# A change to a kernel

A Trainium2 kernel in Tile for eight cores. Each change is traced through the code before it is run; then its result is given, and at the end why.

## The inputs

From the reference program:

~~~python
kernel_name = 'mk_macaron_d1_jaxref_r8_a7ddfe'
_drawn_inputs = setup_float32
def setup_float32(seed: int=0):
    np.random.seed(seed)
    _w = jnp.asarray
    def _L0_attn_setup():
        import jax, jax.numpy as jnp
        import numpy as np
        H = 32
        DN = 128
        DR = 64
        DV = 128
        DQ = DN + DR
        HID = 512
        NEG_INF = -1e+30
        key = jax.random.key(0)
        k0, k1, k2, k3 = jax.random.split(key, 4)
        B, S = (4, 128)
        hidden_states = jax.random.normal(k0, (B, S, HID), dtype=jnp.float32)
        wq = jax.random.normal(k1, (HID, H * DQ), dtype=jnp.float32) * 0.02
        wkv = jax.random.normal(k2, (HID, H * (DN + DV) + DR), dtype=jnp.float32) * 0.02
        wo = jax.random.normal(k3, (H * DV, HID), dtype=jnp.float32) * 0.02
        return {'hidden_states': hidden_states, 'wq': wq, 'wkv': wkv, 'wo': wo}
    _L0_attn_in = _L0_attn_setup()
    def _L0_ffn_setup():
        import jax, jax.numpy as jnp
        import numpy as np
        BATCH, SEQ, D = (2, 256, 512)
        K, TOPK, RANK = (64, 16, 16)
        ALPHA = 32.0
        SCALING = ALPHA / RANK
        key = jax.random.key(0)
        k1, k2, k3, k4 = jax.random.split(key, 4)
        x = jax.random.normal(k1, (BATCH, SEQ, D), dtype=jnp.float32)
        A = jax.random.normal(k2, (K, RANK, D), dtype=jnp.float32) * 0.02
        B = jax.random.normal(k3, (K, D, RANK), dtype=jnp.float32) * 0.02
        Wr = jax.random.normal(k4, (K, D), dtype=jnp.float32) * 0.02
        return {'x': x, 'A': A, 'B': B, 'Wr': Wr}
    _L0_ffn_in = _L0_ffn_setup()
    _d = {'L0_attn_hidden_states': _L0_attn_in['hidden_states'], 'L0_attn_wq': _L0_attn_in['wq'], 'L0_attn_wkv': _L0_attn_in['wkv'], 'L0_attn_wo': _L0_attn_in['wo'], 'L0_ffn_A': _L0_ffn_in['A'], 'L0_ffn_B': _L0_ffn_in['B'], 'L0_ffn_Wr': _L0_ffn_in['Wr']}
    _x0 = _d['L0_attn_hidden_states']
    _d['L0_attn_hidden_states'] = jax.random.normal(jax.random.fold_in(jax.random.key(0), 1), (4, 256, 512), dtype=_x0.dtype)
    del _x0
    return _d
def setup_float32(seed=0):
    import zlib
    import numpy as np
    out = dict(_drawn_inputs(seed))
    spreads = {}
    factors = {'L0_attn_wq': 4.189, 'L0_ffn_A': 2.73, 'L0_ffn_Wr': 2.896}
    for name, (base, spread) in spreads.items():
        noise = np.random.default_rng([zlib.crc32(name.encode()), seed]).standard_normal(out[name].shape)
        drawn = base * np.exp(spread * noise) if base else spread * noise
        out[name] = jnp.asarray(drawn.astype(out[name].dtype))
    for name, factor in factors.items():
        out[name] = (out[name] * factor).astype(out[name].dtype)
    return out
def setup_inputs():
    return {k: jnp.asarray(v).astype(jnp.bfloat16) for k, v in setup_float32(0).items()}
~~~

## The kernel

This version passes the check below.

~~~python
from concourse import mybir, bass
from concourse.libnrt import PhysicalAddress, get_dma_mask_from_physical, logical_to_physical_core_id
BF = mybir.dt.bfloat16
F32 = mybir.dt.float32
AF = mybir.ActivationFunctionType
ALU = mybir.AluOpType
ENG = mybir.EngineType
NEG = -3.0e38
BIG = 1.0e30
H = 16
def input_shard_spec():
    return {
        "L0_attn_hidden_states": (("core_a", "core_b"), "hbm", None),
        "L0_attn_wq": (None, "hbm"),
        "L0_attn_wo": ("hbm", None),
    }
def _phys(arm, rank):
    return logical_to_physical_core_id(arm.logical - arm.logical % 8 + rank, arm.node_id_4, trn_type="TRN2")
def _peer(arm, rank):
    ph = _phys(arm, rank)
    return PhysicalAddress.from_phys(ph, node_id=arm.node_id_4), get_dma_mask_from_physical(arm.pa.phys, ph)
def _engines_to(arm, src, dst):
    return bin(get_dma_mask_from_physical(_phys(arm, src), _phys(arm, dst))).count("1")
def kernel(tc, ins, outs):
    nc = tc.nc
    out = outs[0]
    x_d = ins["L0_attn_hidden_states"]
    wq_d = ins["L0_attn_wq"]
    wkv_d = ins["L0_attn_wkv"]
    wo_d = ins["L0_attn_wo"]
    a_d = ins["L0_ffn_A"]
    b_d = ins["L0_ffn_B"]
    wr_d = ins["L0_ffn_Wr"]
    with tc.sbuf_pool(name="const", bufs=1) as cp, tc.sbuf_pool(name="work", bufs=3) as wp, tc.psum_pool(name="ps", bufs=1) as pa:
        x_sb = cp.tile([128, 512], BF, name="x_sb")
        x1 = cp.tile([128, 512], F32, name="x1")
        x2 = cp.tile([128, 512], F32, name="x2")
        a_sb = cp.tile([128, 8, 512], BF, name="a_sb")
        at = cp.tile([128, 8, 4, 128], BF, name="at")
        b_raw = cp.tile([128, 256, 16], BF, name="b_raw")
        b2 = cp.tile([128, 8, 512], BF, name="b2")
        wr_sb = cp.tile([64, 512], BF, name="wr_sb")
        wrT = cp.tile([128, 4, 64], BF, name="wrT")
        wq = cp.tile([128, 4, H, 192], BF, name="wq")
        wk = cp.tile([128, 4, H * 128], BF, name="wk")
        wv = cp.tile([128, 4, H * 128], BF, name="wv")
        wo = cp.tile([128, H, 512], BF, name="wo")
        ident = cp.tile([128, 128], BF, name="ident")
        mask = cp.tile([128, 384], F32, name="mask")
        epst = cp.tile([128, 1], F32, name="epst")
        xnT = cp.tile([128, 2, 4, 128], BF, name="xnT")
        attnT = cp.tile([128, H, 256], BF, name="attnT")
        part = cp.tile([128, 512], BF, name="part")
        recv = cp.tile([128, 512], BF, name="recv")
        gath = cp.tile([128, 2, 8, 256], BF, name="gath")
        nc.sync.dma_start(out=x_sb[:], in_=x_d.rearrange("o t d -> (o t) d"))
        nc.scalar.dma_start(out=wr_sb[:], in_=wr_d[:, :])
        a_v = a_d.rearrange("k (rh rr) d -> rh k rr d", rh=2)
        for rh in range(2):
            nc.sync.dma_start(out=a_sb[64 * rh:64 * rh + 64], in_=a_v[rh])
        b_v = b_d.rearrange("k (dh d) r -> dh k (d r)", dh=2)
        for dh in range(2):
            nc.sync.dma_start(out=b_raw[64 * dh:64 * dh + 64].rearrange("p d r -> p (d r)"), in_=b_v[dh])
        par_sp = nc.sync.snap(nc.sync.partition_id() % 2)
        par_act = nc.scalar.snap(nc.scalar.partition_id() % 2)
        par_dve = nc.vector.snap(nc.vector.partition_id() % 2)
        wq_v = wq_d.rearrange("(c p) (h e) -> p c h e", p=128, e=192)
        wkv_v = wkv_d.rearrange("(c p) e -> p c e", p=128)
        wo_v = wo_d.rearrange("(h p) e -> p h e", p=128)
        for g in range(4):
            hs = slice(4 * g, 4 * g + 4)
            nc.sync.dma_start(out=wq[:, :, hs, :], in_=wq_v[:, :, hs, :])
            nc.sync.dma_start(out=wk[:, :, 512 * g:512 * g + 512], in_=wkv_v[:, :, bass.ds(par_sp * 2048 + 512 * g, 512)])
            nc.sync.dma_start(out=wv[:, :, 512 * g:512 * g + 512], in_=wkv_v[:, :, bass.ds(par_sp * 2048 + (4096 + 512 * g), 512)])
            nc.sync.dma_start(out=wo[:, hs, :], in_=wo_v[:, hs, :])
        nc.gpsimd.memset(ident[:], 0.0)
        nc.gpsimd.affine_select(out=ident[:], in_=ident[:], compare_op=ALU.not_equal, fill=1.0, base=0,
                                pattern=[[-1, 128]], channel_multiplier=1)
        nc.vector.memset(epst[:], 1e-5)
        nc.scalar.preload_act_table_set("natural_log_exp_and_others")
        nc.gpsimd.memset(gath[:], 0.0)
        nc.gpsimd.memset(mask[:], 0.0)
        for o in (0, 256):
            nc.gpsimd.affine_select(out=mask[:, o:o + 128], in_=mask[:, o:o + 128], compare_op=ALU.is_ge, fill=BIG,
                                    base=0, pattern=[[-1, 128]], channel_multiplier=1)
        def layernorm(dst, src):
            st = wp.tile([128, 6], F32, name="ln_st")
            mv = wp.tile([128, 2], F32, name="ln_mv")
            rs = wp.tile([128, 1], F32, name="ln_rs")
            nc.vector.bn_stats(st[:], src)
            nc.vector.bn_aggr(mv[:], st[:])
            nc.scalar.activation(rs[:], mv[:, 1:2], AF.Ln, bias=epst[:])
            nc.scalar.activation(rs[:], rs[:], AF.Exp, scale=-0.5)
            nc.vector.tensor_scalar(dst, src, mv[:, 0:1], rs[:], op0=ALU.subtract, op1=ALU.mult)
        def transpose_tok(dst, src, copy):
            ps = pa.tile([128, 4, 128], BF, name="ps_x", tag="tr")
            for c in range(4):
                nc.tensor.transpose(ps[:, c, :], src[:, 128 * c:128 * c + 128], ident[:])
            copy(dst, ps[:])
        def route(x_in):
            xn = wp.tile([128, 512], BF, name="xn")
            xt = wp.tile([128, 4, 128], BF, name="xt")
            layernorm(xn[:], x_in)
            transpose_tok(xt[:], xn, nc.vector.tensor_copy)
            pss = pa.tile([128, 64], F32, name="ps_sc", tag="sc", bufs=2)
            for c in range(4):
                nc.tensor.matmul(pss[:], xt[:, c, :], wrT[:, c, :], start=c == 0, stop=c == 3)
            m1 = wp.tile([128, 8], F32, name="m1")
            m2 = wp.tile([128, 8], F32, name="m2")
            s1 = wp.tile([128, 64], F32, name="s1")
            s2 = wp.tile([128, 64], F32, name="s2")
            nm = wp.tile([128, 1], F32, name="nm")
            e = wp.tile([128, 64], F32, name="e")
            g = wp.tile([128, 2, 64], BF, name="g")
            sm = wp.tile([128, 1], F32, name="sm")
            rs = wp.tile([128, 1], F32, name="rs")
            nc.vector.max(m1[:], pss[:])
            nc.vector.tensor_scalar(nm[:], m1[:, 0:1], -1.0, None, op0=ALU.mult)
            nc.vector.match_replace(s1[:], m1[:], pss[:], NEG)
            nc.scalar.activation(e[:], pss[:], AF.Exp, bias=nm[:])
            nc.vector.max(m2[:], s1[:])
            nc.vector.match_replace(s2[:], m2[:], s1[:], NEG)
            nc.vector.scalar_tensor_tensor(g[:, 0, :], s2[:], NEG, e[:], op0=ALU.is_le, op1=ALU.mult, accum_out=sm[:])
            nc.vector.tensor_copy(g[:, 1, :], g[:, 0, :])
            nc.vector.reciprocal(rs[:], sm[:])
            return xt, g, rs
        def gates_T(g):
            psg = pa.tile([128, 128], BF, name="ps_g", tag="acc")
            nc.tensor.transpose(psg[:], g[:].rearrange("p a b -> p (a b)"), ident[:])
            gt = wp.tile([128, 128], BF, name="gt")
            nc.scalar.copy(gt[:], psg[:])
            return gt
        def hidden(xt, gt):
            hg = wp.tile([128, 8, 128], BF, name="hg")
            for q in range(2):
                psh = pa.tile([128, 4, 128], F32, name="ps_h", tag="mm", bufs=2)
                for r in range(4):
                    for c in range(4):
                        nc.tensor.matmul(psh[:, r, :], at[:, 4 * q + r, c, :], xt[:, c, :], start=c == 0, stop=c == 3)
                nc.vector.tensor_tensor(hg[:, 4 * q:4 * q + 4, :], psh[:], gt[:, None, :].broadcast_to([128, 4, 128]), op=ALU.mult)
            return hg
        with tc.collective(replica_groups=[list(range(8))], shared_outs=[xnT[:], recv[:], gath[:]], sems=4) as cc:
            ps = pa.tile([128, 4, 64], BF, name="ps_wr", tag="tr")
            for c in range(4):
                nc.tensor.transpose(ps[:, c, :], wr_sb[:, 128 * c:128 * c + 128], ident[0:64, 0:64])
            nc.vector.tensor_copy(wrT[:], ps[:])
            xt, g, rs = route(x_sb[:])
            for r in range(0, 8, 2):
                ps = pa.tile([128, 2, 4, 128], BF, name="ps_a", tag=("tr", "acc")[r // 2 % 2])
                for rr in range(2):
                    for c in range(4):
                        nc.tensor.transpose(ps[:, rr, c, :], a_sb[:, r + rr, 128 * c:128 * c + 128], ident[:])
                (nc.vector.tensor_copy if r % 4 else nc.scalar.copy)(at[:, r:r + 2], ps[:])
            gt = gates_T(g)
            hg = hidden(xt, gt)
            for r in range(0, 8, 2):
                for dh in range(2):
                    psb = pa.tile([128, 2, 256], F32, name="ps_b", tag=("mm", "sc")[dh], bufs=2)
                    dp = slice(64 * dh, 64 * dh + 64)
                    for rr in range(2):
                        for rh in range(2):
                            nc.tensor.matmul(psb[64 * rh:64 * rh + 64, rr, :], ident[dp, dp], b_raw[dp, :, 8 * rh + r + rr],
                                             start=True, stop=True)
                    (nc.vector.tensor_copy if dh else nc.scalar.copy)(b2[:, r:r + 2, 256 * dh:256 * dh + 256], psb[:])
            pso = pa.tile([128, 512], F32, name="ps_o", tag="mm", bufs=2)
            for r in range(8):
                nc.tensor.matmul(pso[:], hg[:, r, :], b2[:, r, :], start=r == 0, stop=r == 7)
            nc.vector.scalar_tensor_tensor(x1[:], pso[:], rs[:], x_sb[:], op0=ALU.mult, op1=ALU.add)
            xn = wp.tile([128, 512], BF, name="xn")
            layernorm(xn[:], x1[:])
            transpose_tok(xnT[:, bass.ds(par_act, 1), :, :], xn, nc.scalar.copy)
            for arm in tc.SwitchCoreId([ENG.Pool], n=512):
                r = arm.logical % 8
                pe, msk = _peer(arm, r ^ 1)
                cc.remote_dma(xnT[:, r & 1], xnT[:, r & 1], remote_sem=cc.sems[0], pid=pe.pnc,
                              routing_id=pe.rid, dma_engine_mask=msk)
            cc.wait_inc(cc.sems[0], 16, acquire=[xnT[:]])
            pswo = pa.tile([128, 2, 512], F32, name="pswo")
            qT, kT, vT, psV, pn_of, pT_of = {}, {}, {}, {}, {}, {}
            def proj_q(p):
                qT[p] = wp.tile([128, 2, 256], BF, name="qT")
                ps = pa.tile([128, 2, 256], F32, name="ps_q", tag="mm", bufs=2)
                for hh in range(2):
                    for c in range(4):
                        nc.tensor.matmul(ps[:, hh, :], wq[:, c, 2 * p + hh, 0:128], xnT[:, :, c, :], start=c == 0, stop=c == 3)
                nc.scalar.activation(qT[p][:], ps[:], AF.Copy, scale=-(192.0 ** -0.5))
            def proj_k(p):
                kT[p] = wp.tile([128, 2, 256], BF, name="kT")
                ps = pa.tile([128, 2, 256], F32, name="ps_k", tag="mm", bufs=2)
                for hh in range(2):
                    h = 2 * p + hh
                    for c in range(4):
                        nc.tensor.matmul(ps[:, hh, :], wk[:, c, 128 * h:128 * h + 128], xnT[:, :, c, :], start=c == 0, stop=c == 3)
                nc.scalar.copy(kT[p][:], ps[:])
            def proj_v(q, t, part_):
                if part_ == 0:
                    vT[q, t] = wp.tile([128, 512], BF, name=f"v{t}", bufs=2)
                    psV[t] = pa.tile([128, 512], F32, name="ps_v", tag="mm", bufs=2)
                for c in (0, 1) if part_ == 0 else (2, 3):
                    nc.tensor.matmul(psV[t][:], xnT[:, t, c, :], wv[:, c, 512 * q:512 * q + 512], start=c == 0, stop=c == 3)
                if part_:
                    nc.scalar.copy(vT[q, t][:], psV[t][:])
            QS = (slice(0, 128), slice(128, 384))
            def scores(h):
                p, hh = divmod(h, 2)
                pss = pa.tile([128, 384], F32, name="ps_s", tag="sc", bufs=2)
                nc.tensor.matmul(pss[:, 0:128], qT[p][:, hh, 0:128], kT[p][:, hh, 0:128], start=True, stop=True)
                nc.tensor.matmul(pss[:, 128:384], qT[p][:, hh, 128:256], kT[p][:, hh, :], start=True, stop=True)
                mn = wp.tile([128, 2], F32, name="mn")
                su = wp.tile([128, 2], F32, name="su")
                ri = wp.tile([128, 2], F32, name="ri")
                pr = wp.tile([128, 384], BF, name="pr")
                pn = pn_of[h] = wp.tile([128, 384], BF, name="pn")
                for qi, sl in enumerate(QS):
                    nc.vector.tensor_tensor_reduce(pss[:, sl], pss[:, sl], mask[:, sl], 1.0, 3.0e38,
                                                   op0=ALU.add, op1=ALU.min, accum_out=mn[:, qi:qi + 1])
                for qi, sl in enumerate(QS):
                    nc.scalar.activation(pr[:, sl], pss[:, sl], AF.Exp, bias=mn[:, qi:qi + 1], scale=-1.0,
                                         accum_out=su[:, qi:qi + 1])
                nc.vector.reciprocal(ri[:], su[:])
                for qi, sl in enumerate(QS):
                    nc.vector.tensor_scalar(pn[:, sl], pr[:, sl], ri[:, qi:qi + 1], None, op0=ALU.mult)
            def transp(h):
                pst = pa.tile([128, 384], BF, name="ps_t", tag="tr")
                for b in range(3):
                    nc.tensor.transpose(pst[:, 128 * b:128 * b + 128], pn_of[h][:, 128 * b:128 * b + 128], ident[:])
                pT_of[h] = wp.tile([128, 384], BF, name="pT")
                nc.vector.tensor_copy(pT_of[h][:], pst[:])
            def pv(h):
                q, hv = h // 4, (h % 4) * 128
                psa = pa.tile([128, 256], F32, name="ps_at", tag="acc")
                nc.tensor.matmul(psa[:], vT[q, 0][:, hv:hv + 128], pT_of[h][:, 0:256], start=True, stop=False)
                nc.tensor.matmul(psa[:, 128:256], vT[q, 1][:, hv:hv + 128], pT_of[h][:, 256:384], start=False, stop=True)
                nc.vector.tensor_copy(attnT[:, h, :], psa[:])
            def wo_mm(h):
                for t in range(2):
                    nc.tensor.matmul(pswo[:, t, :], attnT[:, h, 128 * t:128 * t + 128], wo[:, h, :], start=h == 0, stop=h == H - 1)
            with tc.manual_schedule(engines={ENG.PE}):
                proj_q(0)
                proj_k(0)
                scores(0)
                proj_v(0, 0, 0)
                proj_v(0, 0, 1)
                scores(1)
                proj_v(0, 1, 0)
                proj_v(0, 1, 1)
                proj_q(1)
                proj_k(1)
                for i in range(H):
                    if i + 2 < H:
                        scores(i + 2)
                    transp(i)
                    p = i // 2 + 2
                    if p < H // 2:
                        (proj_k if i % 2 else proj_q)(p)
                    pv(i)
                    if i // 4 < 3:
                        proj_v(i // 4 + 1, i % 4 // 2, i % 2)
                    if i:
                        wo_mm(i - 1)
                wo_mm(H - 1)
            own = wp.tile([128, 512], F32, name="own")
            nc.scalar.copy(part[:], pswo[:, bass.ds(1 - par_act, 1), :])
            nc.vector.tensor_tensor(own[:], x1[:], pswo[:, bass.ds(par_dve, 1), :], op=ALU.add)
            for arm in tc.SwitchCoreId([ENG.Pool], n=512):
                pe, msk = _peer(arm, arm.logical % 8 ^ 1)
                cc.remote_dma(recv[:], part[:], remote_sem=cc.sems[1], pid=pe.pnc, routing_id=pe.rid, dma_engine_mask=msk)
            cc.wait_inc(cc.sems[1], 16, acquire=[recv[:]])
            nc.vector.tensor_tensor(x2[:], own[:], recv[:], op=ALU.add)
            xt, g, rs = route(x2[:])
            gt = gates_T(g)
            hg = hidden(xt, gt)
            out_v = out.rearrange("b (t p) d -> p (b t) d", p=128)
            for hf in range(2):
                cs = slice(256 * hf, 256 * hf + 256)
                pso = pa.tile([128, 256], F32, name="ps_o", tag="mm", bufs=2)
                for r in range(8):
                    nc.tensor.matmul(pso[:], hg[:, r, :], b2[:, r, cs], start=r == 0, stop=r == 7)
                nc.vector.scalar_tensor_tensor(gath[:, hf, 0, :], pso[:], rs[:], x2[:, cs], op0=ALU.mult, op1=ALU.add)
            for hf in range(2):
                for arm in tc.SwitchCoreId([ENG.Pool], n=512):
                    r = arm.logical % 8
                    if r:
                        pe, msk = _peer(arm, 0)
                        cc.remote_dma(gath[:, hf, r, :], gath[:, hf, 0, :], remote_sem=cc.sems[2 + hf], pid=pe.pnc,
                                      routing_id=pe.rid, dma_engine_mask=msk)
                    else:
                        cc.wait_inc(cc.sems[2 + hf], sum(_engines_to(arm, q, 0) for q in range(1, 8)), acquire=[gath[:, hf]])
            for hf in range(2):
                nc.sync.dma_start(out=out_v[:, :, 256 * hf:256 * hf + 256], in_=gath[:, hf])
~~~

## The check

Each version is built for the chip and then run in the instruction-level simulator with its race detector on. The run must end, and the outputs must be finite and agree with the reference within bounds. A version can fail by a data race, a semaphore race, a deadlock, NaN or inf, wrong values, a read of memory that it has not written, or a refusal by the build. The simulator fills memory that was never written with NaN and refuses most reads of bytes that still belong to an earlier tile. Tile gives a tile its slot at its first write; tiles of one tag take their slots in the order in which the code first writes them, while other ready work may be reordered; a deadlock over slots is found when the kernel is built.

## Change 1, to the kernel above

~~~diff
--- before.py
+++ after.py
@@ -10,9 +10,11 @@
 H = 16
 def input_shard_spec():
     return {
-        "L0_attn_hidden_states": (("core_a", "core_b"), "hbm", None),
+        "L0_attn_hidden_states": (("core_a", "core_b"), None, None),
         "L0_attn_wq": (None, "hbm"),
         "L0_attn_wo": ("hbm", None),
+        "L0_ffn_A": (None, "hbm", None),
+        "L0_ffn_B": (None, None, "hbm"),
     }
 def _phys(arm, rank):
     return logical_to_physical_core_id(arm.logical - arm.logical % 8 + rank, arm.node_id_4, trn_type="TRN2")
@@ -31,14 +33,15 @@
     a_d = ins["L0_ffn_A"]
     b_d = ins["L0_ffn_B"]
     wr_d = ins["L0_ffn_Wr"]
+    NB = 512 * 8 - 4
     with tc.sbuf_pool(name="const", bufs=1) as cp, tc.sbuf_pool(name="work", bufs=3) as wp, tc.psum_pool(name="ps", bufs=1) as pa:
-        x_sb = cp.tile([128, 512], BF, name="x_sb")
-        x1 = cp.tile([128, 512], F32, name="x1")
+        x_sb = cp.tile([128, 2, 512], BF, name="x_sb")
+        xo = cp.tile([128, 2, 512], F32, name="xo")
+        x1 = cp.tile([128, 2, 512], F32, name="x1")
         x2 = cp.tile([128, 512], F32, name="x2")
-        a_sb = cp.tile([128, 8, 512], BF, name="a_sb")
-        at = cp.tile([128, 8, 4, 128], BF, name="at")
-        b_raw = cp.tile([128, 256, 16], BF, name="b_raw")
-        b2 = cp.tile([128, 8, 512], BF, name="b2")
+        a_sb = cp.tile([128, 4, 512], BF, name="a_sb")
+        at = [cp.tile([128, 4, 4, 128], BF, name=f"at{i}") for i in range(2)]
+        bt = [cp.tile([128, 512 * 8], BF, name=f"bt{i}") for i in range(2)]
         wr_sb = cp.tile([64, 512], BF, name="wr_sb")
         wrT = cp.tile([128, 4, 64], BF, name="wrT")
         wq = cp.tile([128, 4, H, 192], BF, name="wq")
@@ -48,41 +51,43 @@
         ident = cp.tile([128, 128], BF, name="ident")
         mask = cp.tile([128, 384], F32, name="mask")
         epst = cp.tile([128, 1], F32, name="epst")
+        scr = cp.tile([1, 1], BF, name="scr")
         xnT = cp.tile([128, 2, 4, 128], BF, name="xnT")
-        attnT = cp.tile([128, H, 256], BF, name="attnT")
+        attnT = [cp.tile([128, 256], BF, name=f"attnT{h}") for h in range(H)]
+        part1 = [cp.tile([128, 512], BF, name=f"part1_{i}") for i in range(2)]
+        recv1 = [cp.tile([128, 512], BF, name=f"recv1_{i}") for i in range(2)]
         part = cp.tile([128, 512], BF, name="part")
         recv = cp.tile([128, 512], BF, name="recv")
         gath = cp.tile([128, 2, 8, 256], BF, name="gath")
-        nc.sync.dma_start(out=x_sb[:], in_=x_d.rearrange("o t d -> (o t) d"))
+        x_v = x_d.rearrange("o (t p) d -> p (o t) d", p=128)
+        nc.sync.dma_start(out=x_sb[:, 0], in_=x_v[:, 0])
+        nc.scalar.dma_start(out=x_sb[:, 1], in_=x_v[:, 1])
         nc.scalar.dma_start(out=wr_sb[:], in_=wr_d[:, :])
         a_v = a_d.rearrange("k (rh rr) d -> rh k rr d", rh=2)
         for rh in range(2):
             nc.sync.dma_start(out=a_sb[64 * rh:64 * rh + 64], in_=a_v[rh])
-        b_v = b_d.rearrange("k (dh d) r -> dh k (d r)", dh=2)
-        for dh in range(2):
-            nc.sync.dma_start(out=b_raw[64 * dh:64 * dh + 64].rearrange("p d r -> p (d r)"), in_=b_v[dh])
+        b_v = b_d.rearrange("k d r -> k (d r)")
+        for rh in range(2):
+            nc.sync.dma_start(out=bt[0][64 * rh:64 * rh + 64, 0:NB], in_=b_v[:, 4 * rh:4 * rh + NB])
         par_sp = nc.sync.snap(nc.sync.partition_id() % 2)
-        par_act = nc.scalar.snap(nc.scalar.partition_id() % 2)
+        par_pe = nc.tensor.snap(nc.tensor.partition_id() % 2)
         par_dve = nc.vector.snap(nc.vector.partition_id() % 2)
         wq_v = wq_d.rearrange("(c p) (h e) -> p c h e", p=128, e=192)
         wkv_v = wkv_d.rearrange("(c p) e -> p c e", p=128)
         wo_v = wo_d.rearrange("(h p) e -> p h e", p=128)
-        for g in range(4):
+        def load(g, what):
             hs = slice(4 * g, 4 * g + 4)
-            nc.sync.dma_start(out=wq[:, :, hs, :], in_=wq_v[:, :, hs, :])
-            nc.sync.dma_start(out=wk[:, :, 512 * g:512 * g + 512], in_=wkv_v[:, :, bass.ds(par_sp * 2048 + 512 * g, 512)])
-            nc.sync.dma_start(out=wv[:, :, 512 * g:512 * g + 512], in_=wkv_v[:, :, bass.ds(par_sp * 2048 + (4096 + 512 * g), 512)])
-            nc.sync.dma_start(out=wo[:, hs, :], in_=wo_v[:, hs, :])
-        nc.gpsimd.memset(ident[:], 0.0)
-        nc.gpsimd.affine_select(out=ident[:], in_=ident[:], compare_op=ALU.not_equal, fill=1.0, base=0,
-                                pattern=[[-1, 128]], channel_multiplier=1)
-        nc.vector.memset(epst[:], 1e-5)
-        nc.scalar.preload_act_table_set("natural_log_exp_and_others")
-        nc.gpsimd.memset(gath[:], 0.0)
-        nc.gpsimd.memset(mask[:], 0.0)
-        for o in (0, 256):
-            nc.gpsimd.affine_select(out=mask[:, o:o + 128], in_=mask[:, o:o + 128], compare_op=ALU.is_ge, fill=BIG,
-                                    base=0, pattern=[[-1, 128]], channel_multiplier=1)
+            cs = slice(512 * g, 512 * g + 512)
+            if what == "v":
+                nc.sync.dma_start(out=wv[:, :, cs], in_=wkv_v[:, :, bass.ds(par_sp * 2048 + (4096 + 512 * g), 512)])
+            elif what == "q":
+                nc.sync.dma_start(out=wq[:, :, hs, :], in_=wq_v[:, :, hs, :])
+            elif what == "k":
+                nc.sync.dma_start(out=wk[:, :, cs], in_=wkv_v[:, :, bass.ds(par_sp * 2048 + 512 * g, 512)])
+            else:
+                nc.sync.dma_start(out=wo[:, hs, :], in_=wo_v[:, hs, :])
+        for what in "vqk":
+            load(0, what)
         def layernorm(dst, src):
             st = wp.tile([128, 6], F32, name="ln_st")
             mv = wp.tile([128, 2], F32, name="ln_mv")
@@ -92,19 +97,12 @@
             nc.scalar.activation(rs[:], mv[:, 1:2], AF.Ln, bias=epst[:])
             nc.scalar.activation(rs[:], rs[:], AF.Exp, scale=-0.5)
             nc.vector.tensor_scalar(dst, src, mv[:, 0:1], rs[:], op0=ALU.subtract, op1=ALU.mult)
-        def transpose_tok(dst, src, copy):
-            ps = pa.tile([128, 4, 128], BF, name="ps_x", tag="tr")
+        def transpose_tok(dst, src, copy, tag="tr"):
+            ps = pa.tile([128, 4, 128], BF, name="ps_x", tag=tag)
             for c in range(4):
                 nc.tensor.transpose(ps[:, c, :], src[:, 128 * c:128 * c + 128], ident[:])
             copy(dst, ps[:])
-        def route(x_in):
-            xn = wp.tile([128, 512], BF, name="xn")
-            xt = wp.tile([128, 4, 128], BF, name="xt")
-            layernorm(xn[:], x_in)
-            transpose_tok(xt[:], xn, nc.vector.tensor_copy)
-            pss = pa.tile([128, 64], F32, name="ps_sc", tag="sc", bufs=2)
-            for c in range(4):
-                nc.tensor.matmul(pss[:], xt[:, c, :], wrT[:, c, :], start=c == 0, stop=c == 3)
+        def topk(pss):
             m1 = wp.tile([128, 8], F32, name="m1")
             m2 = wp.tile([128, 8], F32, name="m2")
             s1 = wp.tile([128, 64], F32, name="s1")
@@ -114,68 +112,97 @@
             g = wp.tile([128, 2, 64], BF, name="g")
             sm = wp.tile([128, 1], F32, name="sm")
             rs = wp.tile([128, 1], F32, name="rs")
-            nc.vector.max(m1[:], pss[:])
+            nc.vector.max(m1[:], pss)
             nc.vector.tensor_scalar(nm[:], m1[:, 0:1], -1.0, None, op0=ALU.mult)
-            nc.vector.match_replace(s1[:], m1[:], pss[:], NEG)
-            nc.scalar.activation(e[:], pss[:], AF.Exp, bias=nm[:])
+            nc.vector.match_replace(s1[:], m1[:], pss, NEG)
+            nc.scalar.activation(e[:], pss, AF.Exp, bias=nm[:])
             nc.vector.max(m2[:], s1[:])
             nc.vector.match_replace(s2[:], m2[:], s1[:], NEG)
             nc.vector.scalar_tensor_tensor(g[:, 0, :], s2[:], NEG, e[:], op0=ALU.is_le, op1=ALU.mult, accum_out=sm[:])
             nc.vector.tensor_copy(g[:, 1, :], g[:, 0, :])
             nc.vector.reciprocal(rs[:], sm[:])
-            return xt, g, rs
-        def gates_T(g):
-            psg = pa.tile([128, 128], BF, name="ps_g", tag="acc")
-            nc.tensor.transpose(psg[:], g[:].rearrange("p a b -> p (a b)"), ident[:])
-            gt = wp.tile([128, 128], BF, name="gt")
-            nc.scalar.copy(gt[:], psg[:])
-            return gt
-        def hidden(xt, gt):
-            hg = wp.tile([128, 8, 128], BF, name="hg")
-            for q in range(2):
-                psh = pa.tile([128, 4, 128], F32, name="ps_h", tag="mm", bufs=2)
-                for r in range(4):
-                    for c in range(4):
-                        nc.tensor.matmul(psh[:, r, :], at[:, 4 * q + r, c, :], xt[:, c, :], start=c == 0, stop=c == 3)
-                nc.vector.tensor_tensor(hg[:, 4 * q:4 * q + 4, :], psh[:], gt[:, None, :].broadcast_to([128, 4, 128]), op=ALU.mult)
-            return hg
-        with tc.collective(replica_groups=[list(range(8))], shared_outs=[xnT[:], recv[:], gath[:]], sems=4) as cc:
-            ps = pa.tile([128, 4, 64], BF, name="ps_wr", tag="tr")
+            return g, rs
+        def router(xt):
+            pss = pa.tile([128, 64], F32, name="ps_sc", tag="sc", bufs=2)
+            for c in range(4):
+                nc.tensor.matmul(pss[:], xt[c], wrT[:, c, :], start=c == 0, stop=c == 3)
+            return pss
+        shared = [recv1[0][:], recv1[1][:], recv[:], gath[:], at[1][:], bt[1][:]]
+        with tc.manual_schedule(engines={ENG.PE, ENG.Pool}), \
+                tc.collective(replica_groups=[list(range(8))], shared_outs=shared, sems=6) as cc:
+            def to_peer(pairs, sem):
+                for arm in tc.SwitchCoreId([ENG.Pool], n=512):
+                    pe, msk = _peer(arm, arm.logical % 8 ^ 1)
+                    for dst, src in pairs:
+                        cc.remote_dma(dst, src, remote_sem=cc.sems[sem], pid=pe.pnc, routing_id=pe.rid, dma_engine_mask=msk)
+                cc.wait_inc(cc.sems[sem], 16 * len(pairs), acquire=[dst for dst, _ in pairs])
+            nc.gpsimd.memset(ident[:], 0.0)
+            nc.gpsimd.affine_select(out=ident[:], in_=ident[:], compare_op=ALU.not_equal, fill=1.0, base=0,
+                                    pattern=[[-1, 128]], channel_multiplier=1)
+            nc.vector.memset(epst[:], 1e-5)
+            nc.scalar.preload_act_table_set("natural_log_exp_and_others")
+            nc.gpsimd.memset(mask[:], 0.0)
+            for o in (0, 256):
+                nc.gpsimd.affine_select(out=mask[:, o:o + 128], in_=mask[:, o:o + 128], compare_op=ALU.is_ge, fill=BIG,
+                                        base=0, pattern=[[-1, 128]], channel_multiplier=1)
+            xt = wp.tile([128, 4, 256], BF, name="xt1", bufs=1)
+            xns = []
+            for t in range(2):
+                xn = wp.tile([128, 512], BF, name="xn")
+                layernorm(xn[:], x_sb[:, t])
+                xns.append(xn)
+            ps = pa.tile([128, 4, 64], BF, name="ps_wr", tag="mm", bufs=2)
             for c in range(4):
                 nc.tensor.transpose(ps[:, c, :], wr_sb[:, 128 * c:128 * c + 128], ident[0:64, 0:64])
-            nc.vector.tensor_copy(wrT[:], ps[:])
-            xt, g, rs = route(x_sb[:])
-            for r in range(0, 8, 2):
+            nc.scalar.copy(wrT[:], ps[:])
+            for t in range(2):
+                transpose_tok(xt[:, :, 128 * t:128 * t + 128], xns[t], nc.scalar.copy, ("tr", "acc")[t])
+            pss = [router([xt[:, c, 128 * t:128 * t + 128] for c in range(4)]) for t in range(2)]
+            grs = [topk(p[:]) for p in pss]
+            for r in range(0, 4, 2):
                 ps = pa.tile([128, 2, 4, 128], BF, name="ps_a", tag=("tr", "acc")[r // 2 % 2])
                 for rr in range(2):
                     for c in range(4):
                         nc.tensor.transpose(ps[:, rr, c, :], a_sb[:, r + rr, 128 * c:128 * c + 128], ident[:])
-                (nc.vector.tensor_copy if r % 4 else nc.scalar.copy)(at[:, r:r + 2], ps[:])
-            gt = gates_T(g)
-            hg = hidden(xt, gt)
-            for r in range(0, 8, 2):
-                for dh in range(2):
-                    psb = pa.tile([128, 2, 256], F32, name="ps_b", tag=("mm", "sc")[dh], bufs=2)
-                    dp = slice(64 * dh, 64 * dh + 64)
-                    for rr in range(2):
-                        for rh in range(2):
-                            nc.tensor.matmul(psb[64 * rh:64 * rh + 64, rr, :], ident[dp, dp], b_raw[dp, :, 8 * rh + r + rr],
-                                             start=True, stop=True)
-                    (nc.vector.tensor_copy if dh else nc.scalar.copy)(b2[:, r:r + 2, 256 * dh:256 * dh + 256], psb[:])
-            pso = pa.tile([128, 512], F32, name="ps_o", tag="mm", bufs=2)
-            for r in range(8):
-                nc.tensor.matmul(pso[:], hg[:, r, :], b2[:, r, :], start=r == 0, stop=r == 7)
-            nc.vector.scalar_tensor_tensor(x1[:], pso[:], rs[:], x_sb[:], op0=ALU.mult, op1=ALU.add)
-            xn = wp.tile([128, 512], BF, name="xn")
-            layernorm(xn[:], x1[:])
-            transpose_tok(xnT[:, bass.ds(par_act, 1), :, :], xn, nc.scalar.copy)
-            for arm in tc.SwitchCoreId([ENG.Pool], n=512):
-                r = arm.logical % 8
-                pe, msk = _peer(arm, r ^ 1)
-                cc.remote_dma(xnT[:, r & 1], xnT[:, r & 1], remote_sem=cc.sems[0], pid=pe.pnc,
-                              routing_id=pe.rid, dma_engine_mask=msk)
-            cc.wait_inc(cc.sems[0], 16, acquire=[xnT[:]])
-            pswo = pa.tile([128, 2, 512], F32, name="pswo")
+                nc.scalar.copy(at[0][:, r:r + 2], ps[:])
+            psh = []
+            for q in range(2):
+                psh.append(pa.tile([128, 2, 256], F32, name="ps_h", tag="mm", bufs=2))
+                for r in range(2):
+                    for c in range(4):
+                        nc.tensor.matmul(psh[q][:, r, :], at[0][:, 2 * q + r, c, :], xt[:, c, :], start=c == 0, stop=c == 3)
+            psg = pa.tile([128, 256], BF, name="ps_g", tag="tr")
+            gt = wp.tile([128, 256], BF, name="gt1", bufs=1)
+            for t in range(2):
+                nc.tensor.transpose(psg[:, 128 * t:128 * t + 128], grs[t][0][:].rearrange("p a b -> p (a b)"), ident[:])
+            nc.scalar.copy(gt[:], psg[:])
+            hg = wp.tile([128, 4, 256], BF, name="hg1", bufs=1)
+            for q in range(2):
+                nc.vector.tensor_tensor(hg[:, 2 * q:2 * q + 2, :], psh[q][:], gt[:, None, :].broadcast_to([128, 2, 256]), op=ALU.mult)
+            b_r = [bt[i][:].rearrange("p (d r) -> p r d", r=8) for i in range(2)]
+            for t in range(2):
+                pso = pa.tile([128, 512], F32, name="ps_o", tag="sc", bufs=2)
+                for r in range(4):
+                    nc.tensor.matmul(pso[:], hg[:, r, 128 * t:128 * t + 128], b_r[0][:, r, :], start=r == 0, stop=r == 3)
+                rs = grs[t][1]
+                nc.scalar.activation(part1[t][:], pso[:], AF.Copy, scale=rs[:])
+                nc.vector.scalar_tensor_tensor(xo[:, t], pso[:], rs[:], x_sb[:, t], op0=ALU.mult, op1=ALU.add)
+                to_peer([(recv1[t][:], part1[t][:])], t)
+            nc.gpsimd.memset(wo[0:1, 0, 0:1], 0.0)
+            load(0, "o")
+            for g in range(1, 4):
+                for what in "qkvo":
+                    load(g, what)
+            nc.gpsimd.memset(gath[:], 0.0)
+            for t in range(2):
+                nc.vector.tensor_tensor(x1[:, t], xo[:, t], recv1[t][:], op=ALU.add)
+                xn = wp.tile([128, 512], BF, name="xn")
+                layernorm(xn[:], x1[:, t])
+                transpose_tok(xnT[:, t], xn, nc.scalar.copy, ("tr", "acc")[t])
+            nc.gpsimd.tensor_copy(scr[:], wo[0:1, H - 1, 0:1])
+            to_peer([(at[1][:], at[0][:]), (bt[1][:, 0:NB], bt[0][:, 0:NB])], 2)
+            ps_peer = pa.tile([128, 512], F32, name="ps_peer")
+            ps_own = pa.tile([128, 512], F32, name="ps_own")
             qT, kT, vT, psV, pn_of, pT_of = {}, {}, {}, {}, {}, {}
             def proj_q(p):
                 qT[p] = wp.tile([128, 2, 256], BF, name="qT")
@@ -231,60 +258,82 @@
                 psa = pa.tile([128, 256], F32, name="ps_at", tag="acc")
                 nc.tensor.matmul(psa[:], vT[q, 0][:, hv:hv + 128], pT_of[h][:, 0:256], start=True, stop=False)
                 nc.tensor.matmul(psa[:, 128:256], vT[q, 1][:, hv:hv + 128], pT_of[h][:, 256:384], start=False, stop=True)
-                nc.vector.tensor_copy(attnT[:, h, :], psa[:])
-            def wo_mm(h):
-                for t in range(2):
-                    nc.tensor.matmul(pswo[:, t, :], attnT[:, h, 128 * t:128 * t + 128], wo[:, h, :], start=h == 0, stop=h == H - 1)
-            with tc.manual_schedule(engines={ENG.PE}):
-                proj_q(0)
-                proj_k(0)
-                scores(0)
-                proj_v(0, 0, 0)
-                proj_v(0, 0, 1)
-                scores(1)
-                proj_v(0, 1, 0)
-                proj_v(0, 1, 1)
-                proj_q(1)
-                proj_k(1)
-                for i in range(H):
-                    if i + 2 < H:
-                        scores(i + 2)
-                    transp(i)
-                    p = i // 2 + 2
-                    if p < H // 2:
-                        (proj_k if i % 2 else proj_q)(p)
-                    pv(i)
-                    if i // 4 < 3:
-                        proj_v(i // 4 + 1, i % 4 // 2, i % 2)
-                    if i:
-                        wo_mm(i - 1)
-                wo_mm(H - 1)
-            own = wp.tile([128, 512], F32, name="own")
-            nc.scalar.copy(part[:], pswo[:, bass.ds(1 - par_act, 1), :])
-            nc.vector.tensor_tensor(own[:], x1[:], pswo[:, bass.ds(par_dve, 1), :], op=ALU.add)
-            for arm in tc.SwitchCoreId([ENG.Pool], n=512):
-                pe, msk = _peer(arm, arm.logical % 8 ^ 1)
-                cc.remote_dma(recv[:], part[:], remote_sem=cc.sems[1], pid=pe.pnc, routing_id=pe.rid, dma_engine_mask=msk)
-            cc.wait_inc(cc.sems[1], 16, acquire=[recv[:]])
-            nc.vector.tensor_tensor(x2[:], own[:], recv[:], op=ALU.add)
-            xt, g, rs = route(x2[:])
-            gt = gates_T(g)
-            hg = hidden(xt, gt)
+                nc.vector.tensor_copy(attnT[h][:], psa[:])
+            def wo_peer(h):
+                nc.tensor.matmul(ps_peer[:], attnT[h][:, bass.ds(par_pe * -128 + 128, 128)], wo[:, h, :], start=h == 0, stop=h == H - 1)
+            def wo_own(h):
+                nc.tensor.matmul(ps_own[:], attnT[h][:, bass.ds(par_pe * 128, 128)], wo[:, h, :], start=h == 0, stop=False)
+            LATE = 8
+            proj_v(0, 0, 0)
+            proj_v(0, 0, 1)
+            proj_q(0)
+            proj_k(0)
+            scores(0)
+            proj_v(0, 1, 0)
+            proj_v(0, 1, 1)
+            scores(1)
+            proj_q(1)
+            proj_k(1)
+            for i in range(H):
+                if i + 2 < H:
+                    scores(i + 2)
+                transp(i)
+                p = i // 2 + 2
+                if p < H // 2:
+                    (proj_k if i % 2 else proj_q)(p)
+                elif i >= H - 4:
+                    wo_own(LATE + i - (H - 4))
+                pv(i)
+                if i // 4 < 3:
+                    proj_v(i // 4 + 1, i % 4 // 2, i % 2)
+                if i:
+                    wo_peer(i - 1)
+                    if i - 1 < LATE:
+                        wo_own(i - 1)
+            wo_peer(H - 1)
+            nc.scalar.copy(part[:, 0:256], ps_peer[:, 0:256])
+            nc.vector.tensor_copy(part[:, 256:512], ps_peer[:, 256:512])
+            to_peer([(recv[:], part[:])], 3)
+            for h in range(LATE + 4, H):
+                wo_own(h)
+            nc.tensor.matmul(ps_own[:], ident[:], recv[:], start=False, stop=True)
+            nc.vector.tensor_tensor(x2[:], ps_own[:], x1[:, bass.ds(par_dve, 1), :].rearrange("p o d -> p (o d)"), op=ALU.add)
+            xn = wp.tile([128, 512], BF, name="xn")
+            xt = wp.tile([128, 4, 128], BF, name="xt2", bufs=1)
+            layernorm(xn[:], x2[:])
+            transpose_tok(xt[:], xn, nc.vector.tensor_copy)
+            pss = router([xt[:, c, :] for c in range(4)])
+            g, rs = topk(pss[:])
+            hs = wp.tile([128, 8, 128], BF, name="hs", bufs=1)
+            for q in range(2):
+                psh = pa.tile([128, 4, 128], F32, name="ps_h2", tag="mm", bufs=2)
+                for r in range(4):
+                    for c in range(4):
+                        nc.tensor.matmul(psh[:, r, :], at[q][:, r, c, :], xt[:, c, :], start=c == 0, stop=c == 3)
+                nc.scalar.copy(hs[:, 4 * q:4 * q + 4], psh[:])
+            psg = pa.tile([128, 128], BF, name="ps_g2", tag="acc")
+            gt = wp.tile([128, 128], BF, name="gt2", bufs=1)
+            nc.tensor.transpose(psg[:], g[:].rearrange("p a b -> p (a b)"), ident[:])
+            nc.vector.tensor_copy(gt[:], psg[:])
+            hg = wp.tile([128, 8, 128], BF, name="hg2", bufs=1)
+            for q in range(4):
+                nc.vector.tensor_tensor(hg[:, 2 * q:2 * q + 2, :], hs[:, 2 * q:2 * q + 2, :],
+                                        gt[:, None, :].broadcast_to([128, 2, 128]), op=ALU.mult)
             out_v = out.rearrange("b (t p) d -> p (b t) d", p=128)
             for hf in range(2):
                 cs = slice(256 * hf, 256 * hf + 256)
-                pso = pa.tile([128, 256], F32, name="ps_o", tag="mm", bufs=2)
+                pso = pa.tile([128, 256], F32, name="ps_o2", tag="mm", bufs=2)
                 for r in range(8):
-                    nc.tensor.matmul(pso[:], hg[:, r, :], b2[:, r, cs], start=r == 0, stop=r == 7)
+                    nc.tensor.matmul(pso[:], hg[:, r, :], b_r[r // 4][:, r % 4, cs], start=r == 0, stop=r == 7)
                 nc.vector.scalar_tensor_tensor(gath[:, hf, 0, :], pso[:], rs[:], x2[:, cs], op0=ALU.mult, op1=ALU.add)
             for hf in range(2):
                 for arm in tc.SwitchCoreId([ENG.Pool], n=512):
                     r = arm.logical % 8
                     if r:
                         pe, msk = _peer(arm, 0)
-                        cc.remote_dma(gath[:, hf, r, :], gath[:, hf, 0, :], remote_sem=cc.sems[2 + hf], pid=pe.pnc,
+                        cc.remote_dma(gath[:, hf, r, :], gath[:, hf, 0, :], remote_sem=cc.sems[4 + hf], pid=pe.pnc,
                                       routing_id=pe.rid, dma_engine_mask=msk)
                     else:
-                        cc.wait_inc(cc.sems[2 + hf], sum(_engines_to(arm, q, 0) for q in range(1, 8)), acquire=[gath[:, hf]])
+                        cc.wait_inc(cc.sems[4 + hf], sum(_engines_to(arm, q, 0) for q in range(1, 8)), acquire=[gath[:, hf]])
             for hf in range(2):
                 nc.sync.dma_start(out=out_v[:, :, 256 * hf:256 * hf + 256], in_=gath[:, hf])
~~~

### Trace

1. Hunks in order.
 - Sharding: x is no longer split over "hbm"; A and B are split on rank (16 to 8 per core).
 - Tiles: `x_sb`, `xo`, `x1` hold 256 tokens; `at` and `bt` become pairs; `scr`, `part1`, `recv1` and 16 `attnT` tiles are new.
 - Loads: B with offset 4·rh and length `NB` = 4092; the weight loads go behind `load`; the `ident`, `mask` and `gath` setup leaves the place before the collective.
 - Helpers: `topk`, `router`.
 - Collective: `shared` is a new list, `sems=6`, manual order for PE and Pool, and `to_peer`.
 - First FFN over half the ranks, partial sums exchanged on sems 0 and 1; `at` and `bt` on sem 2.
 - Attention: `ps_peer`, `ps_own`, `wo_peer`, `wo_own`; exchange on sem 3.
 - Second FFN from `at[q]`, `b_r[q]`; gather on sems 4 and 5.

2. Does the shifted B load give the right ranks? Partition 64·rh+k, column j holds B[k] flat at 4·rh+j, where flat is d·8+rank. `b_r[:, r, d]` is column 8d+r, so it is rank 4·rh+r. At d=0, r=0, rh=1 this is flat 4, rank 4. At d=511, r=3 the column is 4091, the last one written. Columns 4092 to 4095 would be r=4 to 7 at d=511, and only r<4 is used. The source for rh=1 ends at 4+4092=4096, in bounds. `a_sb` has rr=4, hence rank 4·rh+rr, the same pairing.

3. Is the first FFN complete? Each core sums its 8 ranks over 256 tokens; `part1` is pso·rs, `xo` is pso·rs+x, and `x1` adds `recv1`. Both cores route the same tokens, so their gates agree. The result is the full sum, with a bf16 rounding of the peer's half.

4. PSUM: tr 1, acc 1, mm 2, sc 2, `ps_peer` 1, `ps_own` 1 make 8 banks of 2 KiB. `ps_a` is 2·4·128·2 = 2048 bytes and `ps_h` is 2·256·4 = 2048. In PE order the mm tag takes `ps_wr`, `ps_h`, `ps_h`; the second `ps_h` reuses the slot of `ps_wr`, whose only reader is the `wrT` copy. The sc tag takes two router tiles and then two `ps_o`, which wait for `topk`, itself dependent only on earlier work. `ps_g` in tr waits for the copy of `ps_a`. No cycle appears.

5. `part[:, 0:256]` is read by ScalarE and `part[:, 256:512]` by VectorE, both out of `ps_peer`. The Trainium skill's PSUM page says two engines reading one bank and quadrant collide, even on disjoint columns. Tile serialises same-bank accesses by two engines within one tensor, which closes this pair and the two readers of `pso`.

6. Wo accumulation: at i=1, `wo_peer(0)` and `wo_own(0)` start both groups. At i=8 `wo_own(7)` runs. For i=12 to 15, p is 8 or 9, so the elif runs `wo_own(8)` to `wo_own(11)`, whose `attnT` tiles come from pv(8) to pv(11), the last at i=11. After the send, h=12 to 15 run and then `ident` by `recv` with start=False. All 16 heads enter once, plus the peer. With par 0 the peer slice starts at 128 and own at 0; with par 1 they are 0 and 128. The `x1` slice by `par_dve` matches own.

7. Exchange counts: `to_peer` waits for 16·len(pairs). Sems 0, 1 and 3 wait for 16; sem 2 waits for 32 with two DMAs. The DMA page warns about intermediate counts on a shared semaphore, but 32 is the full count of both. Each core sends before it waits, so the pair cannot hang. The sources `at[0]` and `bt[0]` are not written again.

8. Second FFN: hg index 4q+r pairs `at[q][r]` with `b_r[q][r]`, own ranks and then the peer's, the same on both sides. `bt[1]` is received only up to `NB` and read only to column 4091. `hs` and `hg2` are written before they are read.

9. The weight delays: `memset(wo[0:1, 0, 0:1])` precedes `load(0, "o")` as a write after write, and `tensor_copy(scr[:], wo[0:1, H - 1, 0:1])` reads bytes of load(3, "o"). Both are tracked. `scr` has no reader. SBUF growth is modest: the const pool is near 140 KiB against about 208.

10. Buffers that peers write: who touches them locally first? `recv1`, `recv`, `at[1]` and `bt[1]` have no local writer, so a ready signal at the collective's start is enough. `gath` differs. Before, `nc.gpsimd.memset(gath[:], 0.0)` stood ahead of `with tc.collective(...)`, so entry came after it. Now it stands inside, after two `to_peer` calls and the weight loads are issued.

11. Does anything order core 0's memset before the remote writes into `gath[:, hf, r, :]`? Core 0's own Pool order puts the memset before its `cc.wait_inc(cc.sems[4 + hf], ...)`, but that orders the wait and not the arrival. For sender core 1, core 0's sends on sems 2 and 3 follow the memset on Pool, and core 1 waits for them before its gather, but nothing makes Pool wait for the memset before those sends, so this is no edge either. For sender core 2, the sems 0 to 3 link it only to core 3, because `_peer(arm, arm.logical % 8 ^ 1)` stays in the pair. The same holds for cores 3 to 7. Their only link to core 0 is the collective's ready signal for `shared`.

12. Can the ready signal cover it? The signal's place is not printed. If it is given at entry it precedes the memset: core 4 could write its row in core 0's `gath`, and core 0's memset, which covers all eight rows, has no edge to that write. In time the memset would come long before, since the gather ends the kernel, but elapsed time is not an edge for the race detector. A signal held back until after the memset would close it.

13. Weighing: ranks, sums, banks, counts and accumulation close. The access left open is the memset of `gath` inside the collective against the writes of cores 1 to 7, with no printed line that orders them. The forecast is a data race on `gath`. The remaining doubt is whether the collective gives its ready signal for `gath` only after that local write.

Verdict before the run: it fails with a data race (chance of passing: 42 in 100).

### Result

The version failed with a data race.

~~~text
concourse.bass_interp.WorkerRaceCondition: Worker process crashed during simulation: 1 (exit code 1)
Worker 1 raised bass_rust.RaceCondition: Multi-core race on gath_145: prior op issued by core 0, current op issued by core 2 (detected on core 0)
WRITE(gath_145) without proper synchronization with prior op WRITE(gath_145) which is core 0 Pool instruction #12, but this WRITE is only synchronized with core 0 Pool instructions through #4.
Prior Instruction I-1365 :  PL Memset out=[dt.bfloat16@gath_145_set:[[4096, 128], [1, 4096]]] mode=Const constant=0  update:S[Pool_88]++1 layer=timed_kernel
Current Instruction I-3721 :  PL RemoteDMAHostgenTriggerAnt wait:S[monotonic_255]>=R[Pool_monotonic_255_cnt] out=[dt.bfloat16@gath_145_set+512:[[4096, 128], [1, 256]]] in=[dt.bfloat16@gath_145_set:[[4096, 128], [1, 256]]] local_sem_update=SyncUpdate(sync_type='semaphore', id=121, ant_name='DMAHOSTGEN2_88', update_mode='sem-add-imm', update_value=16, update_reg=None) dma_engine_masks=[65535] alu_ops=[0] n_srcs=[1] n_dsts=[1] dst_core_ids=[4] dst_routing_ids=[0] dst_write_sems=[105] dst_write_sem_names=['collective_4_88'] src_core_ids=[256] src_read_sems=[256] src_read_sem_names=['']  layer=time [cut]
Prior Instruction Traceback:
File "kernel.py", line 196, in kernel
nc.gpsimd.memset(gath[:], 0.0)
Current Instruction Traceback:
File "kernel.py", line 334, in kernel
cc.remote_dma(gath[:, hf, r, :], gath[:, hf, 0, :], remote_sem=cc.sems[4 + hf], pid=pe.pnc,
~~~

## Trying a fix

Steps 10 to 12 found it. Prior I-1365 is core 0's `nc.gpsimd.memset(gath[:], 0.0)`, Pool #12; current I-3721 is core 2's send, row 2 (offset 512 = 2·256), `hf` 0, `collective_4_88`. Ordering reaches #4 only. The memset must precede collective entry.

~~~diff
--- before.py
+++ after.py
@@ -128,4 +128,5 @@
                 nc.tensor.matmul(pss[:], xt[c], wrT[:, c, :], start=c == 0, stop=c == 3)
             return pss
+        nc.gpsimd.memset(gath[:], 0.0)
         shared = [recv1[0][:], recv1[1][:], recv[:], gath[:], at[1][:], bt[1][:]]
         with tc.manual_schedule(engines={ENG.PE, ENG.Pool}), \
@@ -194,5 +195,4 @@
                 for what in "qkvo":
                     load(g, what)
-            nc.gpsimd.memset(gath[:], 0.0)
             for t in range(2):
                 nc.vector.tensor_tensor(x1[:, t], xo[:, t], recv1[t][:], op=ALU.add)
~~~

As in the passing kernel, the memset of `gath` now stands before `tc.collective`, so the ready signal for this shared buffer follows it and every peer's write follows the signal. The other received buffers have no local writer. No space or semaphore count changes. The report came from the closing gather, so the earlier exchanges had probably run clean; wrong values or a fault at the final output remain possible. Chance of passing: 90 in 100.

The patched version passed the check.

The run confirms that moving the memset ahead of the collective ends the race; it passed in the simulator and was not run on a chip. "The memset must precede collective entry" is too strong: an arm that leaves core 0's received rows alone would also do. The patch cures the fault and keeps the exchanges. It gives up the late memset, which now stands ahead of the setup of `ident` and before the ready signal.

## Why change 1 failed

The deciding rule comes from the message and `shared_outs`: entry to the collective publishes the buffer, so a local write after entry is not covered by that entry for any remote writer, the paired core included. In the first kernel the memset preceded `with tc.collective(...)`, which protected it.

On a chip only the checker objects: core 0's memset is issued early, while core 2's gather follows its whole attention and second FFN. That is distance in time, not a guarantee, and was not run on a chip.

The trace in hindsight. The forecast before the first run was right. Steps 10 to 12 decided it.

Step 5 is false in "`part[:, 0:256]` is read by ScalarE": the engines write `part` and read `ps_peer`. Step 11 is false in "that orders the wait and not the arrival": `cc.wait_inc` by default runs no wait on Pool, so there is none to order.

Recounted and right: 8 banks, `NB` 4092, 16 heads plus the peer, about 139 KiB of constants.

Step 12 rested on the unprinted place of the ready signal; the message settles that this signal does not cover the memset. Steps 2 to 9 name no second fault, and the patched version keeps those lines and passes.

To carry over. When a local write to a buffer in `shared_outs` moves from before a collective to inside it, check for each remote writer, not only the paired core, that some edge runs from that local write to the remote write.
